# A change to a kernel

A Trainium2 kernel in Tile for eight cores. Each change is traced through the code before it is run; then its result is given, and at the end why.

## The reference

~~~python
import numpy as np
import jax
import jax.numpy as jnp
def _softmax(x, axis=-1):
    return jax.nn.softmax(x, axis=axis)
def _gelu(x):
    return jax.nn.gelu(x, approximate=True)
def _silu(x):
    return jax.nn.silu(x)
def _sigmoid(x):
    return jax.nn.sigmoid(x)
def _layernorm(x, axis=-1, eps=1e-05):
    m = jnp.mean(x, axis=axis, keepdims=True)
    v = jnp.var(x, axis=axis, keepdims=True)
    return (x - m) / jnp.sqrt(v + eps)
def _scatter_add(tgt, idx, src, axis=0):
    return tgt.at[idx].add(src)
def _segment_sum(src, seg, n):
    return jax.ops.segment_sum(src, seg, n)
kernel_name = 'mk_xattn_ffn_d1_seqx_r2_02179f'
def setup_float32(seed: int=0):
    np.random.seed(seed)
    _w = jnp.asarray
    def _rec_inputs():
        import jax
        import jax.numpy as jnp
        _rk = jax.random.key(0)
        x = -0.0003929 + 0.9999 * jax.random.normal(jax.random.fold_in(_rk, 1), (32, 512, 512), jnp.float32)
        _lenS = 512 - jax.random.randint(jax.random.fold_in(_rk, 7), (32,), 0, max(1, 512 // 4) + 1, jnp.int32)
        _lenS2 = 512 - jax.random.randint(jax.random.fold_in(_rk, 8), (32,), 0, max(1, 512 // 4) + 1, jnp.int32)
        _ctx_1024P = jax.random.normal(jax.random.fold_in(_rk, 11), (32, 16, 512), jnp.float32)
        _ctx_1024c = jax.random.dirichlet(jax.random.fold_in(_rk, 511), 0.3 * jnp.ones((16,), jnp.float32), (32, 512))
        _ctx_1024t = jnp.einsum('bsk,bkd->bsd', _ctx_1024c, _ctx_1024P)
        _ctx_1024t = _ctx_1024t * jax.lax.rsqrt(jnp.mean(jnp.square(_ctx_1024t)) + 1e-12) * 0.953939
        ctx_1024 = 2.81802e-05 + 1.00001 * (_ctx_1024t + 0.3 * jax.random.normal(jax.random.fold_in(_rk, 611), (32, 512, 512), jnp.float32))
        return (x, ctx_1024)
    x, ctx_1024 = _rec_inputs()
    def _L0_xattn_setup():
        import jax, jax.numpy as jnp
        import numpy as np
        D = 512
        key = jax.random.key(0)
        ks = jax.random.split(key, 9)
        B, Nq, Nk = (8, 1024, 1024)
        s = 1.0 / np.sqrt(D)
        return {'query': jax.random.normal(ks[0], (B, Nq, D), jnp.float32), 'key': jax.random.normal(ks[1], (B, Nk, D), jnp.float32), 'value': jax.random.normal(ks[2], (B, Nk, D), jnp.float32), 'Wq': jax.random.uniform(ks[3], (D, D), jnp.float32, -s, s), 'bq': jax.random.uniform(ks[4], (D,), jnp.float32, -s, s), 'Wk': jax.random.uniform(ks[5], (D, D), jnp.float32, -s, s), 'bk': jax.random.uniform(ks[6], (D,), jnp.float32, -s, s), 'Wv': jax.random.uniform(ks[7], (D, D), jnp.float32, -s, s), 'bv': jax.random.uniform(ks[8], (D,), jnp.float32, -s, s)}
    _L0_xattn_all = _L0_xattn_setup()
    _L0_xattn_in = {k: v for k, v in _L0_xattn_all.items() if k in ('Wq', 'bq', 'Wk', 'bk', 'Wv', 'bv')}
    del _L0_xattn_all
    def _L0_ffn_setup():
        import jax, jax.numpy as jnp
        import numpy as np
        ALPHA = 1.0
        key = jax.random.key(0)
        ks = jax.random.split(key, 7)
        B, S, IN, OUT = (8, 4096, 512, 512)
        RANK, DDIM, UDIM = (4, 100, 50)
        return {'hidden_states': jax.random.normal(ks[0], (B, S, IN), dtype=jnp.float32), 'W': jax.random.normal(ks[1], (OUT, IN), dtype=jnp.float32) * 0.02, 'b': jax.random.normal(ks[2], (OUT,), dtype=jnp.float32) * 0.02, 'lora_down': jax.random.normal(ks[3], (RANK, DDIM), dtype=jnp.float32) * 0.1, 'lora_up': jax.random.normal(ks[4], (UDIM, RANK), dtype=jnp.float32) * 0.1, 'down_aux': jax.random.normal(ks[5], (DDIM, IN), dtype=jnp.float32) * 0.03, 'up_aux': jax.random.normal(ks[6], (OUT, UDIM), dtype=jnp.float32) * 0.03}
    _L0_ffn_all = _L0_ffn_setup()
    _L0_ffn_in = {k: v for k, v in _L0_ffn_all.items() if k in ('W', 'b', 'lora_down', 'lora_up', 'down_aux', 'up_aux')}
    del _L0_ffn_all
    return {'x': x, 'ctx_1024': ctx_1024, 'L0_xattn_Wq': _L0_xattn_in['Wq'], 'L0_xattn_bq': _L0_xattn_in['bq'], 'L0_xattn_Wk': _L0_xattn_in['Wk'], 'L0_xattn_bk': _L0_xattn_in['bk'], 'L0_xattn_Wv': _L0_xattn_in['Wv'], 'L0_xattn_bv': _L0_xattn_in['bv'], 'L0_ffn_W': _L0_ffn_in['W'], 'L0_ffn_b': _L0_ffn_in['b'], 'L0_ffn_lora_down': _L0_ffn_in['lora_down'], 'L0_ffn_lora_up': _L0_ffn_in['lora_up'], 'L0_ffn_down_aux': _L0_ffn_in['down_aux'], 'L0_ffn_up_aux': _L0_ffn_in['up_aux']}
def reference_float32(x, ctx_1024, L0_xattn_Wq, L0_xattn_bq, L0_xattn_Wk, L0_xattn_bk, L0_xattn_Wv, L0_xattn_bv, L0_ffn_W, L0_ffn_b, L0_ffn_lora_down, L0_ffn_lora_up, L0_ffn_down_aux, L0_ffn_up_aux):
    import jax
    import jax.numpy as jnp
    def _L0_xattn_ref(query, key, value, Wq, bq, Wk, bk, Wv, bv):
        import jax, jax.numpy as jnp
        import numpy as np
        D = 512
        q = jnp.einsum('bnd,ed->bne', query, Wq) + bq
        k = jnp.einsum('bnd,ed->bne', key, Wk) + bk
        v = jnp.einsum('bnd,ed->bne', value, Wv) + bv
        scores = jnp.einsum('bqd,bkd->bqk', q, k)
        attn = jax.nn.softmax(scores, axis=-1)
        return jnp.einsum('bqk,bkd->bqd', attn, v)
    def _L0_ffn_ref(hidden_states, W, b, lora_down, lora_up, down_aux, up_aux):
        import jax, jax.numpy as jnp
        import numpy as np
        ALPHA = 1.0
        lilora_weight = up_aux @ (lora_up @ (lora_down @ down_aux))
        base = jnp.einsum('bsi,oi->bso', hidden_states, W) + b
        delta = jnp.einsum('bsi,oi->bso', hidden_states, lilora_weight)
        return base + ALPHA * delta
    x = x + _L0_xattn_ref(_layernorm(x, axis=-1), ctx_1024, ctx_1024, L0_xattn_Wq, L0_xattn_bq, L0_xattn_Wk, L0_xattn_bk, L0_xattn_Wv, L0_xattn_bv)
    x = x + _L0_ffn_ref(_layernorm(x, axis=-1), L0_ffn_W, L0_ffn_b, L0_ffn_lora_down, L0_ffn_lora_up, L0_ffn_down_aux, L0_ffn_up_aux)
    return x
_drawn_inputs = setup_float32
def setup_float32(seed=0):
    import zlib
    import numpy as np
    out = dict(_drawn_inputs(seed))
    spreads = {}
    factors = {'L0_xattn_bk': 8.0,
     'L0_xattn_bv': 2.705,
     'L0_ffn_b': 3.658,
     'L0_ffn_lora_up': 2.779,
     'L0_ffn_up_aux': 2.762}
    for name, (base, spread) in spreads.items():
        noise = np.random.default_rng([zlib.crc32(name.encode()), seed]).standard_normal(out[name].shape)
        drawn = base * np.exp(spread * noise) if base else spread * noise
        out[name] = jnp.asarray(drawn.astype(out[name].dtype))
    for name, factor in factors.items():
        out[name] = (out[name] * factor).astype(out[name].dtype)
    return out
def setup_inputs():
    return {k: jnp.asarray(v).astype(jnp.bfloat16) for k, v in setup_float32(0).items()}
def reference(**inputs):
    out = reference_float32(**{k: v.astype(jnp.float32) for k, v in inputs.items()})
    return jax.tree.map(lambda v: v.astype(jnp.bfloat16), out)
~~~

## The kernel

This version passes the check below.

~~~python
from concourse import mybir
from concourse.bass import MemoryType
from concourse.libnrt import PhysicalAddress, logical_to_physical_core_id
from concourse.masks import make_identity
from concourse.replica_groups import get_dma_mask_from_physical
P = 128
D = 512
T = 4
NB = 4
EPS = 1e-5
BF = mybir.dt.bfloat16
F32 = mybir.dt.float32
ALU = mybir.AluOpType
ACTF = mybir.ActivationFunctionType
AX = mybir.AxisListType.X
GROUP = [list(range(8))]
def input_shard_spec():
    sh = (("core_a", "core_b", "hbm"), None, None)
    return {"x": sh, "ctx_1024": sh}
def kernel(tc, ins, outs):
    nc = tc.nc
    x, ctx = ins["x"], ins["ctx_1024"]
    V, S, PE, G = nc.vector, nc.scalar, nc.tensor, nc.gpsimd
    outv = outs[0].rearrange("(r b) (t p) d -> b t p r d", b=NB, p=P)
    def tiled(ap):
        return ap.rearrange("(t p) d -> p t d", p=P)
    with (
        tc.sbuf_pool(name="const", bufs=1) as cst,
        tc.tile_pool(name="dr", bufs=1, space=MemoryType.DRAM) as dr,
        tc.sbuf_pool(name="work", bufs=2) as wk,
        tc.sbuf_pool(name="small", bufs=4) as sm,
        tc.psum_pool(name="mm", bufs=6) as pmm,
        tc.psum_pool(name="tp", bufs=2) as ptp,
    ):
        recv_d = dr.tile([2, 7, P, T * D], BF, name="recv_d")
        recv = cst.tile([P, 7, 2, T * D], BF, name="recv")
        xs = [cst.tile([P, T, D], BF, name=f"x{b}") for b in range(NB)]
        xb = [cst.tile([P, T, D], BF, name=f"xb{b}") for b in range(NB)]
        cs = [wk.tile([P, T, D], BF, name="cs") for b in range(NB)]
        wq = cst.tile([P, T, D], BF, name="wq")
        wkk = cst.tile([P, T, D], BF, name="wkk")
        wvT = cst.tile([P, T, D], BF, name="wvT")
        wvn = cst.tile([P, T, D], BF, name="wvn")
        wfn = cst.tile([P, T, D], BF, name="wfn")
        m_sb = cst.tile([P, T, D], BF, name="m_sb")
        wfT = cst.tile([P, T, D], BF, name="wfT")
        ident = cst.tile([P, P], BF, name="ident")
        bv_bc = cst.tile([P, D], BF, name="bv_bc")
        b_bc = cst.tile([P, D], BF, name="b_bc")
        bq_c = cst.tile([P, T], BF, name="bq_c")
        c_col = cst.tile([P, T], F32, name="c_col")
        ldT = cst.tile([100, 4], BF, name="ldT")
        lup = cst.tile([50, 4], BF, name="lup")
        dax = cst.tile([100, D], BF, name="dax")
        uax = cst.tile([P, T, 50], BF, name="uax")
        uaxT = cst.tile([50, D], BF, name="uaxT")
        t1 = cst.tile([4, D], BF, name="t1")
        t2 = cst.tile([4, D], BF, name="t2")
        eps_c = cst.tile([P, 1], F32, name="eps_c")
        junk = cst.tile([P, D], BF, name="junk")
        S.preload_act_table_set("natural_log_exp_and_others")
        wqv, wkv = tiled(ins["L0_xattn_Wq"]), tiled(ins["L0_xattn_Wk"])
        V.memset(junk[:], 0.0)
        for h in (0, 2):
            nc.sync.dma_start(wq[:, h:h + 2, :], wqv[:, h:h + 2, :])
            nc.sync.dma_start(wkk[:, h:h + 2, :], wkv[:, h:h + 2, :])
        nc.sync.dma_start(cs[0][:], tiled(ctx[0]))
        nc.sync.dma_start(wvn[:], tiled(ins["L0_xattn_Wv"]))
        nc.sync.dma_start(xs[0][:], tiled(x[0]))
        with nc.allow_non_contiguous_dma(reason="small"):
            nc.sync.dma_start(bq_c[:], ins["L0_xattn_bq"].rearrange("(t p) -> p t", p=P))
            nc.sync.dma_start(ldT[:], ins["L0_ffn_lora_down"].rearrange("r d -> d r"))
        nc.sync.dma_start(dax[:], ins["L0_ffn_down_aux"][:])
        nc.sync.dma_start(lup[:], ins["L0_ffn_lora_up"][:])
        nc.sync.dma_start(uax[:], tiled(ins["L0_ffn_up_aux"]))
        nc.sync.dma_start(wfn[:], tiled(ins["L0_ffn_W"]))
        nc.sync.dma_start(cs[1][:], tiled(ctx[1]))
        nc.sync.dma_start(xs[1][:], tiled(x[1]))
        nc.sync.dma_start(bv_bc[:], ins["L0_xattn_bv"][:].partition_broadcast(P))
        nc.sync.dma_start(b_bc[:], ins["L0_ffn_b"][:].partition_broadcast(P))
        for b in range(2, NB):
            nc.sync.dma_start(cs[b][:], tiled(ctx[b]))
            nc.sync.dma_start(xs[b][:], tiled(x[b]))
        V.memset(eps_c[:], EPS)
        make_identity(nc, ident[:])
        for b in range(NB):
            for t in range(T):
                G.tensor_add(xb[b][:, t, :], xs[b][:, t, :], bv_bc[:])
        def land(b, s):
            return recv_d[b, s] if b < 2 else recv[:, s, b - 2, :]
        def center_rows(dst, src):
            st = sm.tile([P, 6], F32, name="stw")
            mv = sm.tile([P, 2], F32, name="mvw")
            V.bn_stats(st[:], src)
            V.bn_aggr(mv[:], st[:])
            V.tensor_scalar(dst, src, mv[:, 0:1], None, ALU.subtract)
        def prep_m():
            pss = [pmm.tile([P, D], F32, name="mm") for _ in range(T)]
            for e in range(T):
                for dt in range(T):
                    PE.matmul(pss[dt][:], wq[:, e, dt * P:(dt + 1) * P], wkk[:, e, :], start=e == 0, stop=e == T - 1)
            for dt in range(T):
                if dt % 2:
                    V.tensor_copy(m_sb[:, dt, :], pss[dt][:])
                else:
                    S.copy(m_sb[:, dt, :], pss[dt][:])
            ps = pmm.tile([P, D], F32, name="mm")
            for dt in range(T):
                for e in range(T):
                    PE.matmul(ps[:, dt:dt + 1], wkk[:, e, dt * P:(dt + 1) * P], bq_c[:, e:e + 1], start=e == 0, stop=e == T - 1)
            V.tensor_copy(c_col[:], ps[:, 0:T])
        def warm():
            ps = pmm.tile([P, D], F32, name="mm")
            for _ in range(7):
                PE.matmul(ps[:], junk[:, 0:P], junk[:], start=True, stop=True)
        def u_f0():
            tp = ptp.tile([P, 2, T, P], BF, name="tp")
            for t in range(T):
                PE.transpose(tp[0:50, 0, t, :], uax[:, t, :], ident[:])
            S.copy(uaxT[:].rearrange("p (t n) -> p t n", t=T), tp[0:50, 0, :, :])
            ps = pmm.tile([P, D], F32, name="mm")
            PE.matmul(ps[0:4, :], ldT[:], dax[:], start=True, stop=True)
            S.copy(t1[:], ps[0:4, :])
        def u_f1():
            ps = pmm.tile([P, D], F32, name="mm")
            PE.matmul(ps[0:4, :], lup[:], uaxT[:], start=True, stop=True)
            S.copy(t2[:], ps[0:4, :])
        def u_fw(t):
            ps = pmm.tile([P, D], F32, name="mm")
            PE.matmul(ps[:], t2[:, t * P:(t + 1) * P], t1[:], start=True, stop=True)
            we = wk.tile([P, D], F32, name="we")
            V.tensor_add(we[:], ps[:], wfn[:, t, :])
            center_rows(wq[:, t, :], we[:])
        def transpose_pair(dst, src, t0, eng):
            tp = ptp.tile([P, 2, T, P], BF, name="tp")
            for j in range(2):
                for k in range(T):
                    PE.transpose(tp[:, j, k, :], src[:, t0 + j, k * P:(k + 1) * P], ident[:])
            o = dst[:, :, t0 * P:(t0 + 2) * P].rearrange("p k (j n) -> p j k n", j=2)
            if eng is V:
                V.tensor_copy(o, tp[:])
            else:
                S.copy(o, tp[:])
        def transpose_tile(dst, src, t):
            tp = ptp.tile([P, T, P], BF, name="tp")
            for k in range(T):
                PE.transpose(tp[:, k, :], src[:, t, k * P:(k + 1) * P], ident[:])
            S.copy(dst[:, :, t * P:(t + 1) * P], tp[:])
        def stats1(b):
            mv = sm.tile([P, T, 2], F32, name="mva")
            for t in range(T):
                st = sm.tile([P, 6], F32, name="sta")
                V.bn_stats(st[:], xs[b][:, t, :])
                V.bn_aggr(mv[:, t, :], st[:])
            rstd = sm.tile([P, T], F32, name="rstda")
            S.activation(rstd[:], mv[:, :, 1], ACTF.Ln, bias=eps_c[:])
            S.activation(rstd[:], rstd[:], ACTF.Exp, scale=-0.5)
            xn = wk.tile([P, T, D], BF, name="xn", bufs=1)
            for t in range(T):
                V.tensor_scalar(xn[:, t, :], xs[b][:, t, :], mv[:, t, 0:1], rstd[:, t:t + 1], ALU.subtract, ALU.mult)
            return xn
        st_b = [dict() for _ in range(NB)]
        def u_ln(b):
            st_b[b]["xn"] = stats1(b)
        def u_ct(b, t0):
            if t0 == 0:
                st_b[b]["cT"] = wk.tile([P, T, D], BF, name="cT")
            transpose_pair(st_b[b]["cT"], cs[b], t0, S if t0 else V)
        def u_xt(b, t0):
            if t0 == 0:
                st_b[b]["xT"] = wk.tile([P, T, D], BF, name="xT")
            transpose_pair(st_b[b]["xT"], st_b[b]["xn"], t0, S if t0 else V)
        def u_v(b, t):
            if t == 0:
                st_b[b]["v"] = wk.tile([P, T, D], BF, name="v")
            ps = mm4(st_b[b]["cT"], t, wvT)
            S.copy(st_b[b]["v"][:, t, :], ps[:])
        def u_q(b, e):
            if e == 0:
                st_b[b]["qT"] = wk.tile([P, T, D], BF, name="qT")
            ps = mm4(m_sb, e, st_b[b]["xT"])
            V.tensor_scalar(st_b[b]["qT"][:, e, :], ps[:], c_col[:, e:e + 1], None, ALU.add)
        def mm4(lhs, t, rhs):
            ps = pmm.tile([P, D], F32, name="mm")
            for k in range(T):
                PE.matmul(ps[:], lhs[:, k, t * P:(t + 1) * P], rhs[:, k, :], start=k == 0, stop=k == T - 1)
            return ps
        def u_s(b, t):
            d = st_b[b]
            if t == 0:
                for n in ("p", "pT", "x1", "x1T"):
                    d[n] = wk.tile([P, T, D], BF, name=n)
            ps = mm4(d["qT"], t, d["cT"])
            nm = sm.tile([P, 1], F32, name="nm")
            V.reduce_max(nm[:], ps[:], AX, negate=True)
            rs = sm.tile([P, 1], F32, name="rs")
            ri = d["ri", t] = sm.tile([P, 1], F32, name="ri")
            S.activation(d["p"][:, t, :], ps[:], ACTF.Exp, bias=nm[:], accum_out=rs[:])
            V.reciprocal(ri[:], rs[:])
        def u_pt(b, t):
            transpose_tile(st_b[b]["pT"], st_b[b]["p"], t)
        def u_av(b, t):
            d = st_b[b]
            ps = mm4(d["pT"], t, d["v"])
            x1 = d["x1"]
            sx = sm.tile([P, 1], F32, name="sx")
            V.scalar_tensor_tensor(x1[:, t, :], ps[:], d["ri", t][:], xb[b][:, t, :], ALU.mult, ALU.add, accum_out=sx[:])
            nmean = sm.tile([P, 1], F32, name="nmean")
            V.tensor_scalar(nmean[:], sx[:], -1.0 / D, None, ALU.mult)
            ss = sm.tile([P, 1], F32, name="ss")
            d["nmean", t], d["ss", t] = nmean, ss
        def u_x1t(b, t):
            d = st_b[b]
            transpose_tile(d["x1T"], d["x1"], t)
            ss = d["ss", t]
            S.activation(junk[:], d["x1"][:, t, :], ACTF.Square, bias=d["nmean", t][:], accum_out=ss[:])
            r2 = d["r2", t] = sm.tile([P, 1], F32, name="r2")
            S.activation(r2[:], ss[:], ACTF.Ln, bias=eps_c[:], scale=1.0 / D)
            S.activation(r2[:], r2[:], ACTF.Exp, scale=-0.5)
            x1b = d["x1b", t] = wk.tile([P, D], BF, name="x1b")
            V.tensor_add(x1b[:], d["x1"][:, t, :], b_bc[:])
        def u_ffn(b, t):
            d = st_b[b]
            ps = mm4(d["x1T"], t, wfT)
            V.scalar_tensor_tensor(xb[b][:, t, :], ps[:], d["r2", t][:], d["x1b", t][:], ALU.mult, ALU.add)
        def go(f, j):
            if 0 <= j < NB * T:
                f(j // T, j % T)
        def slot(i, fill_a, fill_b):
            go(u_pt, i)
            go(u_x1t, i - 1)
            go(u_s, i + 1)
            for f in fill_a:
                f()
            go(u_av, i)
            go(u_ffn, i - 1)
            for f in fill_b:
                f()
        def front(b):
            if b >= NB:
                return [([], [])] * T
            return [
                ([lambda: u_ln(b), lambda: u_ct(b, 0)], [lambda: u_ct(b, 2), lambda: u_v(b, 0)]),
                ([lambda: u_v(b, 1), lambda: u_xt(b, 0)], [lambda: u_v(b, 2), lambda: u_xt(b, 2)]),
                ([lambda: u_v(b, 3), lambda: u_q(b, 0)], [lambda: u_q(b, 1)]),
                ([lambda: u_q(b, 2)], [lambda: u_q(b, 3)]),
            ]
        warm()
        prep_m()
        u_ct(0, 0)
        u_ct(0, 2)
        transpose_pair(wvT, wvn, 0, V)
        transpose_pair(wvT, wvn, 2, S)
        u_ln(0)
        u_v(0, 0)
        u_v(0, 1)
        u_xt(0, 0)
        u_f0()
        u_v(0, 2)
        u_xt(0, 2)
        u_f1()
        u_v(0, 3)
        for t in range(T):
            u_q(0, t)
            u_fw(t)
        u_s(0, 0)
        fr = front(1)
        for f in fr[0][0] + fr[0][1]:
            f()
        transpose_pair(wfT, wq, 0, V)
        transpose_pair(wfT, wq, 2, S)
        for b in range(NB):
            nf = front(b + 2)
            for t in range(T):
                slot(b * T + t, *(fr[t + 1] if t < T - 1 else nf[0]))
            fr = nf
        slot(NB * T, [], [])
        pieces = [(b, t) for b in range(NB) for t in range(T)]
        with tc.collective(replica_groups=GROUP, shared_outs=[recv[:], recv_d[:]], sems=len(pieces)) as cc:
            for arm in tc.SwitchCoreId([mybir.EngineType.Pool, mybir.EngineType.SP], n=128):
                lg = arm.logical
                r = lg % 8
                root = logical_to_physical_core_id(lg - r, arm.node_id_4)
                if r:
                    dst = PhysicalAddress.from_phys(root, node_id=arm.node_id_4)
                    mask = get_dma_mask_from_physical(int(arm) % 128, root)
                    mask = sum(1 << i for i in [i for i in range(16) if mask >> i & 1][:8])
                    for i, (b, t) in enumerate(pieces):
                        cc.remote_dma(
                            land(b, r - 1)[:, t * D:(t + 1) * D], xb[b][:, t, :],
                            remote_sem=cc.sems[i], pid=dst.pnc, routing_id=dst.rid, dma_engine_mask=mask,
                        )
                else:
                    cc.wait_entry_barrier(synchronizes=[recv[:], recv_d[:]])
                    for i, (b, t) in enumerate(pieces):
                        nc.sync.dma_start(outv[b, t, :, 0, :], xb[b][:, t, :])
                        cols = slice(t * D, (t + 1) * D)
                        got = recv_d[b][:, :, cols] if b < 2 else recv[:, :, b - 2, cols]
                        cc.wait_inc(cc.sems[i], 7 * 8, acquire=[got])
                        src = got.rearrange("s p d -> p s d") if b < 2 else got
                        nc.sync.dma_start(outv[b, t, :, 1:8, :], src)
~~~

## The check

Each version is built for the chip and then run in the instruction-level simulator with its race detector on. The run must end, and the outputs must be finite and agree with the reference within bounds. A version can fail by a data race, a semaphore race, a deadlock, NaN or inf, wrong values, a read of memory that it has not written, or a refusal by the build. The simulator fills memory that was never written with NaN and refuses most reads of bytes that still belong to an earlier tile. Tile gives a tile its slot at its first write; tiles of one tag take their slots in the order in which the code first writes them, while other ready work may be reordered; a deadlock over slots is found when the kernel is built. The race detector takes semaphore waits and drains, with what follows from them, as order. Queue order serves between TensorE's matmuls and transposes, except in the row-tile case below; on another engine it does not order a compute instruction's write after an earlier compute instruction's read, whatever the distance. It also counts as data races, when nothing orders them, two engines on one PSUM bank and 32-partition quadrant, reads included; two matmuls from different row tiles of one tiling mode into one bank and quadrant; and two Pool instructions in which different Q7 cores both read or both write the same 16 partitions, the cores being counted from each operand's start partition. A wait on an engine's compute instruction covers its earlier compute instructions. Most reads of SBUF or PSUM bytes last written under another tensor's name are refused, padding included.

## Change 1, to the kernel above

~~~diff
--- before.py
+++ after.py
@@ -6,6 +6,8 @@
 P = 128
 D = 512
 T = 4
+R = 8
+C = D // R
 NB = 4
 EPS = 1e-5
 BF = mybir.dt.bfloat16
@@ -15,8 +17,14 @@
 AX = mybir.AxisListType.X
 GROUP = [list(range(8))]
 def input_shard_spec():
-    sh = (("core_a", "core_b", "hbm"), None, None)
-    return {"x": sh, "ctx_1024": sh}
+    every = ("core_a", "core_b", "hbm")
+    return {
+        "x": (every, None, None),
+        "ctx_1024": (every, None, None),
+        "L0_xattn_Wk": (None, every),
+        "L0_ffn_W": (every, None),
+        "L0_ffn_up_aux": (every, None),
+    }
 def kernel(tc, ins, outs):
     nc = tc.nc
     x, ctx = ins["x"], ins["ctx_1024"]
@@ -38,12 +46,16 @@
         xb = [cst.tile([P, T, D], BF, name=f"xb{b}") for b in range(NB)]
         cs = [wk.tile([P, T, D], BF, name="cs") for b in range(NB)]
         wq = cst.tile([P, T, D], BF, name="wq")
-        wkk = cst.tile([P, T, D], BF, name="wkk")
+        wks = cst.tile([P, T, C], BF, name="wks")
         wvT = cst.tile([P, T, D], BF, name="wvT")
         wvn = cst.tile([P, T, D], BF, name="wvn")
-        wfn = cst.tile([P, T, D], BF, name="wfn")
         m_sb = cst.tile([P, T, D], BF, name="m_sb")
-        wfT = cst.tile([P, T, D], BF, name="wfT")
+        wfs = cst.tile([C, D], BF, name="wfs")
+        wcs = cst.tile([C, D], BF, name="wcs")
+        m_own = cst.tile([P, T * C + 2], BF, name="m_own")
+        m_all = cst.tile([P, R, T * C + 2], BF, name="m_all")
+        wf_own = cst.tile([P, T * C], BF, name="wf_own")
+        wf_all = cst.tile([P, R, T * C], BF, name="wf_all")
         ident = cst.tile([P, P], BF, name="ident")
         bv_bc = cst.tile([P, D], BF, name="bv_bc")
         b_bc = cst.tile([P, D], BF, name="b_bc")
@@ -52,28 +64,27 @@
         ldT = cst.tile([100, 4], BF, name="ldT")
         lup = cst.tile([50, 4], BF, name="lup")
         dax = cst.tile([100, D], BF, name="dax")
-        uax = cst.tile([P, T, 50], BF, name="uax")
-        uaxT = cst.tile([50, D], BF, name="uaxT")
+        uas = cst.tile([C, 50], BF, name="uas")
+        uasT = cst.tile([50, C], BF, name="uasT")
         t1 = cst.tile([4, D], BF, name="t1")
-        t2 = cst.tile([4, D], BF, name="t2")
+        t2 = cst.tile([4, C], BF, name="t2")
         eps_c = cst.tile([P, 1], F32, name="eps_c")
         junk = cst.tile([P, D], BF, name="junk")
         S.preload_act_table_set("natural_log_exp_and_others")
-        wqv, wkv = tiled(ins["L0_xattn_Wq"]), tiled(ins["L0_xattn_Wk"])
         V.memset(junk[:], 0.0)
-        for h in (0, 2):
-            nc.sync.dma_start(wq[:, h:h + 2, :], wqv[:, h:h + 2, :])
-            nc.sync.dma_start(wkk[:, h:h + 2, :], wkv[:, h:h + 2, :])
+        nc.sync.dma_start(wq[:], tiled(ins["L0_xattn_Wq"]))
+        with nc.allow_non_contiguous_dma(reason="small"):
+            nc.scalar.dma_start(wks[:], tiled(ins["L0_xattn_Wk"]))
+            nc.scalar.dma_start(bq_c[:], ins["L0_xattn_bq"].rearrange("(t p) -> p t", p=P))
         nc.sync.dma_start(cs[0][:], tiled(ctx[0]))
         nc.sync.dma_start(wvn[:], tiled(ins["L0_xattn_Wv"]))
         nc.sync.dma_start(xs[0][:], tiled(x[0]))
         with nc.allow_non_contiguous_dma(reason="small"):
-            nc.sync.dma_start(bq_c[:], ins["L0_xattn_bq"].rearrange("(t p) -> p t", p=P))
             nc.sync.dma_start(ldT[:], ins["L0_ffn_lora_down"].rearrange("r d -> d r"))
         nc.sync.dma_start(dax[:], ins["L0_ffn_down_aux"][:])
         nc.sync.dma_start(lup[:], ins["L0_ffn_lora_up"][:])
-        nc.sync.dma_start(uax[:], tiled(ins["L0_ffn_up_aux"]))
-        nc.sync.dma_start(wfn[:], tiled(ins["L0_ffn_W"]))
+        nc.sync.dma_start(uas[:], ins["L0_ffn_up_aux"][:])
+        nc.sync.dma_start(wfs[:], ins["L0_ffn_W"][:])
         nc.sync.dma_start(cs[1][:], tiled(ctx[1]))
         nc.sync.dma_start(xs[1][:], tiled(x[1]))
         nc.sync.dma_start(bv_bc[:], ins["L0_xattn_bv"][:].partition_broadcast(P))
@@ -83,54 +94,64 @@
             nc.sync.dma_start(xs[b][:], tiled(x[b]))
         V.memset(eps_c[:], EPS)
         make_identity(nc, ident[:])
-        for b in range(NB):
-            for t in range(T):
-                G.tensor_add(xb[b][:, t, :], xs[b][:, t, :], bv_bc[:])
         def land(b, s):
             return recv_d[b, s] if b < 2 else recv[:, s, b - 2, :]
-        def center_rows(dst, src):
-            st = sm.tile([P, 6], F32, name="stw")
-            mv = sm.tile([P, 2], F32, name="mvw")
-            V.bn_stats(st[:], src)
-            V.bn_aggr(mv[:], st[:])
-            V.tensor_scalar(dst, src, mv[:, 0:1], None, ALU.subtract)
         def prep_m():
-            pss = [pmm.tile([P, D], F32, name="mm") for _ in range(T)]
-            for e in range(T):
-                for dt in range(T):
-                    PE.matmul(pss[dt][:], wq[:, e, dt * P:(dt + 1) * P], wkk[:, e, :], start=e == 0, stop=e == T - 1)
-            for dt in range(T):
-                if dt % 2:
-                    V.tensor_copy(m_sb[:, dt, :], pss[dt][:])
-                else:
-                    S.copy(m_sb[:, dt, :], pss[dt][:])
             ps = pmm.tile([P, D], F32, name="mm")
             for dt in range(T):
                 for e in range(T):
-                    PE.matmul(ps[:, dt:dt + 1], wkk[:, e, dt * P:(dt + 1) * P], bq_c[:, e:e + 1], start=e == 0, stop=e == T - 1)
-            V.tensor_copy(c_col[:], ps[:, 0:T])
+                    PE.matmul(ps[:, dt * C:(dt + 1) * C], wq[:, e, dt * P:(dt + 1) * P], wks[:, e, :], start=e == 0, stop=e == T - 1)
+            for h in range(2):
+                for e in range(T):
+                    PE.matmul(ps[h * C:(h + 1) * C, T * C:T * C + 1], wks[:, e, :], bq_c[:, e:e + 1], start=e == 0, stop=e == T - 1)
+            S.copy(m_own[:, 0:T * C], ps[:, 0:T * C])
+            hi = m_own[:, T * C:T * C + 1]
+            V.tensor_copy(hi, ps[:, T * C:T * C + 1])
+            V.tensor_sub(m_own[:, T * C + 1:], ps[:, T * C:T * C + 1], hi)
         def warm():
             ps = pmm.tile([P, D], F32, name="mm")
             for _ in range(7):
                 PE.matmul(ps[:], junk[:, 0:P], junk[:], start=True, stop=True)
-        def u_f0():
+        def prep_f():
             tp = ptp.tile([P, 2, T, P], BF, name="tp")
-            for t in range(T):
-                PE.transpose(tp[0:50, 0, t, :], uax[:, t, :], ident[:])
-            S.copy(uaxT[:].rearrange("p (t n) -> p t n", t=T), tp[0:50, 0, :, :])
+            PE.transpose(tp[0:50, 0, 0, 0:C], uas[:], ident[0:C, 0:C])
+            S.copy(uasT[:], tp[0:50, 0, 0, 0:C])
             ps = pmm.tile([P, D], F32, name="mm")
             PE.matmul(ps[0:4, :], ldT[:], dax[:], start=True, stop=True)
-            S.copy(t1[:], ps[0:4, :])
-        def u_f1():
-            ps = pmm.tile([P, D], F32, name="mm")
-            PE.matmul(ps[0:4, :], lup[:], uaxT[:], start=True, stop=True)
-            S.copy(t2[:], ps[0:4, :])
-        def u_fw(t):
-            ps = pmm.tile([P, D], F32, name="mm")
-            PE.matmul(ps[:], t2[:, t * P:(t + 1) * P], t1[:], start=True, stop=True)
-            we = wk.tile([P, D], F32, name="we")
-            V.tensor_add(we[:], ps[:], wfn[:, t, :])
-            center_rows(wq[:, t, :], we[:])
+            V.tensor_copy(t1[:], ps[0:4, :])
+            ps = pmm.tile([P, D], F32, name="mm")
+            PE.matmul(ps[0:4, 0:C], lup[:], uasT[:], start=True, stop=True)
+            S.copy(t2[:], ps[0:4, 0:C])
+            ps = pmm.tile([P, D], F32, name="mm")
+            PE.matmul(ps[0:C, :], t2[:], t1[:], start=True, stop=True)
+            we = wk.tile([C, D], F32, name="we", bufs=1)
+            V.tensor_add(we[:], ps[0:C, :], wfs[:])
+            st = sm.tile([C, 6], F32, name="stw")
+            mv = sm.tile([C, 2], F32, name="mvw")
+            V.bn_stats(st[:], we[:])
+            V.bn_aggr(mv[:], st[:])
+            V.tensor_scalar(wcs[:], we[:], mv[:, 0:1], None, ALU.subtract)
+            tp = ptp.tile([P, 2, T, P], BF, name="tp")
+            for k in range(T):
+                PE.transpose(tp[:, 0, k, 0:C], wcs[:, k * P:(k + 1) * P], ident[0:C, 0:C])
+            S.copy(wf_own[:].rearrange("p (k c) -> p k c", k=T), tp[:, 0, :, 0:C])
+        def gather():
+            with tc.collective(replica_groups=GROUP, shared_outs=[m_all[:], wf_all[:]], sems=2) as cc:
+                for sem, every, own in zip(cc.sems, (m_all, wf_all), (m_own, wf_own)):
+                    cc.remote_dma_broadcast_einops(every[:], own[:], remote_sem=sem, repeat="R p f -> S p R f")
+                for sem, every in zip(cc.sems, (m_all, wf_all)):
+                    cc.wait_inc(sem, 16, acquire=[every[:]])
+            for h in range(2):
+                half = slice(h * C, (h + 1) * C)
+                V.tensor_add(c_col[half, :], m_all[half, h::2, T * C], m_all[half, h::2, T * C + 1])
+            for e in range(T):
+                V.tensor_copy(
+                    m_sb[:, e, :].rearrange("p (k r c) -> p k r c", k=T, r=2),
+                    m_all[:, 2 * e:2 * e + 2, 0:T * C].rearrange("p r (k c) -> p k r c", k=T),
+                )
+            for b in range(NB):
+                for t in range(T):
+                    G.tensor_add(xb[b][:, t, :], xs[b][:, t, :], bv_bc[:])
         def transpose_pair(dst, src, t0, eng):
             tp = ptp.tile([P, 2, T, P], BF, name="tp")
             for j in range(2):
@@ -178,7 +199,9 @@
         def u_q(b, e):
             if e == 0:
                 st_b[b]["qT"] = wk.tile([P, T, D], BF, name="qT")
-            ps = mm4(m_sb, e, st_b[b]["xT"])
+            ps = pmm.tile([P, D], F32, name="mm")
+            for k in range(T):
+                PE.matmul(ps[:], m_sb[:, e, k * P:(k + 1) * P], st_b[b]["xT"][:, k, :], start=k == 0, stop=k == T - 1)
             V.tensor_scalar(st_b[b]["qT"][:, e, :], ps[:], c_col[:, e:e + 1], None, ALU.add)
         def mm4(lhs, t, rhs):
             ps = pmm.tile([P, D], F32, name="mm")
@@ -221,7 +244,9 @@
             V.tensor_add(x1b[:], d["x1"][:, t, :], b_bc[:])
         def u_ffn(b, t):
             d = st_b[b]
-            ps = mm4(d["x1T"], t, wfT)
+            ps = pmm.tile([P, D], F32, name="mm")
+            for k in range(T):
+                PE.matmul(ps[:], d["x1T"][:, k, t * P:(t + 1) * P], wf_all[:, :, k * C:(k + 1) * C], start=k == 0, stop=k == T - 1)
             V.scalar_tensor_tensor(xb[b][:, t, :], ps[:], d["r2", t][:], d["x1b", t][:], ALU.mult, ALU.add)
         def go(f, j):
             if 0 <= j < NB * T:
@@ -254,21 +279,18 @@
         u_ln(0)
         u_v(0, 0)
         u_v(0, 1)
+        prep_f()
+        gather()
         u_xt(0, 0)
-        u_f0()
         u_v(0, 2)
         u_xt(0, 2)
-        u_f1()
         u_v(0, 3)
         for t in range(T):
             u_q(0, t)
-            u_fw(t)
         u_s(0, 0)
         fr = front(1)
         for f in fr[0][0] + fr[0][1]:
             f()
-        transpose_pair(wfT, wq, 0, V)
-        transpose_pair(wfT, wq, 2, S)
         for b in range(NB):
             nf = front(b + 2)
             for t in range(T):
~~~

### Trace

1. The diff, hunk by hunk.
- Constants: `R = 8`, `C = 64`.
- Shard spec: Wk is split on axis 1; W and up_aux on axis 0.
- Tiles: `wkk`, `wfn`, `wfT`, `uax`, `uaxT` go. `wks`, `wfs`, `wcs`, `m_own`, `m_all`, `wf_own`, `wf_all`, `uas`, `uasT` come; `t2` narrows.
- Loads: Wk and bq move to the ScalarE queue; W and up_aux load as 64-row shards.
- The Pool adds into `xb` move into `gather`; `center_rows` is inlined.
- `prep_m` computes 64 columns of M plus a bias column in one `mm` tile; `prep_f` replaces `u_f0`, `u_f1`, `u_fw`.
- `gather`: a collective with two semaphores, then the building of `c_col` and `m_sb`.
- `u_q` and `u_ffn` get new operand indices; the call order changes.

2. Shapes of the shards. Wk is (512, 512), so a core holds [512, 64]; `tiled` gives [128, 4, 64], which is `wks`. W becomes [64, 512] = `wfs`; up_aux becomes [64, 50] = `uas`. All three match. The 128-byte runs of Wk sit inside `allow_non_contiguous_dma`.

3. `prep_m`, one bank. `ps[:, dt * C:(dt + 1) * C]` takes columns 0-63, 64-127, 128-191, 192-255 for dt 0..3. Could the `start` of dt=1 destroy dt=0? The Trainium skill's PSUM page says `first_mm` clears bits over the bank and written quadrants, not data, and a group is hurt only if it is still open. Each dt runs e=0..3 to its end before the next begins, so none is open.

4. The bias column. h=0 writes partitions 0-63, h=1 partitions 64-127, both column 256. M is 64 and the starts are 0 and 64, legal column tiles. Every matmul has K=128, so no second row tile exists. Columns 0-257 of 512 fit the bank. Both halves hold the same 64 values, c for d' = 64r + c.

5. Evacuation. `S.copy(m_own[:, 0:T * C], ps[:, 0:T * C])` and `V.tensor_copy(hi, ...)` read one bank from two engines. Both go through the same tile `ps`, and same-bank accesses by two engines within a tensor are serialized by the framework. `V.tensor_sub` takes one PSUM and one SBUF input, which is legal; its read of `hi` after VectorE's own write is a tracked tile dependency. m_own's 258 columns are all written: 256 by ScalarE, 256 and 257 by VectorE.

6. `prep_f`. The transpose takes [64, 50] with `ident[0:C, 0:C]` into `tp[0:50, 0, 0, 0:C]`: output [50, 64], bf16, an even count from an aligned start. `t1` is [4, 512]. `t2` is lup [50, 4] against uasT [50, 64], giving [4, 64]. `t2[:]`, `t1[:]` give [64, 512] in `ps[0:C, :]`. The centring is over the 512 inputs of each output row, as before. The four transposes of `wcs` give [128, 64] at `tp[:, 0, k, 0:C]`. The copy reads exactly [128, 4, 64], so no unwritten PSUM word is read. Result: wf_own[p, 64k + c] = Wc[64r + c, 128k + p]. Row tiles all begin at partition 0.

7. Slots. `prep_f` draws two `tp` tiles, each read by a copy before the next use, and three `mm` tiles, each evacuated. `we` has one buffer and one writer. Does any reader of an older slot stand behind a later writer? The second `tp` waits only for earlier copies, all written ahead of it in code. No cycle is seen.

8. Gather, transfer. `remote_dma_broadcast_einops(every[:], own[:], ..., repeat="R p f -> S p R f")`: source [128, 258], destination [128, 8, 258], with R the sender's place. Is `wait_inc(sem, 16)` the right count? In the passing tail eight mask engines times seven senders give `7 * 8`, one count per engine. Here 16 engines over 8 destinations would give 2 per sender, and 8 senders give 16. That division is inside the helper, which is not printed. It agrees with the constant if self is among the destinations. Each tensor has its own semaphore, so increments for `m_all` cannot satisfy the wait for `wf_all`.

9. Gather, order. Could a peer write `m_all` before this core is ready? `m_all` and `wf_all` are const tiles with one buffer, written only by this collective and named in `shared_outs`; no earlier local access to them exists. Readers come after `acquire=[every[:]]`. The tail uses its own collective and own `sems`. How the helper performs its entry barrier is not printed. No DMA transposes exist, so the skill's warning about X-bar transposes beside remote writes does not bite.

10. `c_col`. For h=0, `m_all[0:64, 0::2, 256]` picks r = 0, 2, 4, 6, shape [64, 4]; for h=1, r = 1, 3, 5, 7 at partitions 64-127. Needed: c_col[p, e] for d' = 128e + p, where p = 64h + c, so r = 2e + h. It agrees. Both SBUF inputs start in the same quadrant, 0 or 2, so the skill's VectorE hang condition on differing quadrants is not met.

11. `m_sb`. e=0 reads slots 0-1, e=3 slots 6-7. m_sb[p, e, 128k + 64r + c] = m_all[p, 2e + r, 64k + c] = M[128k + p, 128e + 64r + c]. `u_q` uses `m_sb[:, e, k * P:(k + 1) * P]` as the stationary for contraction block k and output block e: correct. All four e slabs are written before `u_q(0, 0)`.

12. `u_ffn`. The moving operand `wf_all[:, :, k * C:(k + 1) * C]` is [128, 8, 64], 512 columns in order o = 64r + c, with row i = 128k + p. The output is `ps[:]` of 512 fp32, one bank. Three dims against two: the element counts agree and the runs are contiguous over 64 elements. Values are right; whether the builder compares shapes by product is not shown.

13. Moved Pool adds. `xb` is first read in `u_av`, after `gather` in code. The operands all start at partition 0, so each Q7 core keeps its own partitions. If the collective's waits sit on Pool, the adds only run later.

14. SP queue. `cs[2]` and `cs[3]` reuse slots of `cs[0]` and `cs[1]`; `cs[1]` is released by `u_ct(1, 2)`, which stands behind `u_q(0)` and the gather in code. Could the gather stand behind the load of `cs[3]`? That load enters the order only once its slot is free, after the transposes that follow the gather in priority. The gather itself needs only m_own and wf_own, fed by loads ahead of `cs[2]`. No cycle.

15. Removed `wq` overwrite: `wq` is now only read. Space: three 4 KiB tiles go, two of about 4 KiB plus small ones come, and `we` halves, so it does not grow.

16. Weighing. No fault was found in the indices, banks or slots. The riskiest new access is the read of `m_all` and `wf_all` after remote writes, closed by `cc.wait_inc(sem, 16, acquire=[every[:]])` if the helper's count is 2 per sender. The remaining doubts are that count and the 3-D moving operand. The forecast is a pass.

Verdict before the run: it passes the check (chance of passing: 77 in 100).

### Result

The version passed the check.

## Why change 1 passed

A near version produced NaN or inf:

~~~text
concourse.bass_interp.WorkerFailure: Worker process crashed during simulation: 3 (exit code 1)
Worker 3 raised bass_rust.NonfiniteError: m_own_132 has 2 nan elements, 0.006056201550387597%
~~~

From that version to this one:

~~~diff
--- before.py
+++ after.py
@@ -106,5 +106,7 @@
                     PE.matmul(ps[h * C:(h + 1) * C, T * C:T * C + 1], wks[:, e, :], bq_c[:, e:e + 1], start=e == 0, stop=e == T - 1)
             S.copy(m_own[:, 0:T * C], ps[:, 0:T * C])
-            S.copy(m_own[:, T * C:].bitcast(F32), ps[:, T * C:T * C + 1])
+            hi = m_own[:, T * C:T * C + 1]
+            V.tensor_copy(hi, ps[:, T * C:T * C + 1])
+            V.tensor_sub(m_own[:, T * C + 1:], ps[:, T * C:T * C + 1], hi)
         def warm():
             ps = pmm.tile([P, D], F32, name="mm")
@@ -142,5 +144,5 @@
             for h in range(2):
                 half = slice(h * C, (h + 1) * C)
-                V.tensor_copy(c_col[half, :], m_all[half, h::2, T * C:].bitcast(F32)[:, :, 0])
+                V.tensor_add(c_col[half, :], m_all[half, h::2, T * C], m_all[half, h::2, T * C + 1])
             for e in range(T):
                 V.tensor_copy(
~~~

The place most easily broken is the bias column, the one quantity sent through the bf16 tile `m_own` at more than bf16 precision. The passing version writes it as two genuine bf16 numbers: `V.tensor_copy(hi, ...)` rounds the PSUM value, `V.tensor_sub(m_own[:, T * C + 1:], ...)` stores the remainder, and `gather` adds both into the fp32 `c_col`. Both are finite and the sum restores most of the precision that one rounding loses.

The near version wrote the raw fp32 word with `m_own[:, T * C:].bitcast(F32)`. Read at the tile's own dtype, a word's two halves are bf16 elements, and the low half is arbitrary mantissa bits, which can spell a NaN. The message says `m_own_132 has 2 nan elements`: 2 of 128 × 258 = 33,024 elements is 0.006056 %. Likely these are one low half seen twice, because `for h in range(2)` puts the same 64 values on partitions 0-63 and 64-127. The deciding rule, that contents read at the tile's own dtype are judged as that dtype, comes from the message. The printed readers took the word back as fp32, so a bit-preserving copy would lose nothing on a chip (not run).

The transfer holds too: each of 8 senders adds 2, which meets `cc.wait_inc(sem, 16, acquire=[every[:]])`, and the acquired buffers' later readers wait.

The trace in hindsight. The forecast was right. Steps 8 to 12 decided it: transfer count, index maps and operand order. One count is off by one: step 4's "Columns 0-257" should be columns 0-256 of `ps`, since nothing writes column 257 of `ps`; its conclusion that they fit the bank stands. Step 5 checked who writes columns 256 and 257, but no step asked why the bias is split in two, or what a raw fp32 word in a bf16 tile would look like; that risk was missed. Step 8 rested on the unprinted helper; the settled rule of 2 per sender to every receiver gives 16 and closes it. Step 13's "If the collective's waits sit on Pool" is settled for `wait_inc`: the default `wait_inc` executes nothing and holds no engine. The pass also settles step 12's doubt: the build took the three-dimensional moving operand.

To carry over. When fp32 values are packed into a bf16 tile for a transfer that reads it at the tile's own dtype, check that every element is finite at that dtype: a bitcast word's low half can be a NaN pattern, while a rounded high part plus a remainder cannot become one from a finite value of ordinary size.
